# A change to a kernel

A Trainium2 kernel in raw Bass. Each change is traced through the code before it is run; then its result is given, and at the end why.

## The kernel

This version passes the check below. Parts that the changes do not touch are left out, as marked.

~~~python
from contextlib import ExitStack
import numpy as np
import concourse.bass as bass
from concourse import mybir
F32 = mybir.dt.float32
BF16 = mybir.dt.bfloat16
I32 = mybir.dt.int32
U32 = mybir.dt.uint32
ALU = mybir.AluOpType
ACT = mybir.ActivationFunctionType
AX = mybir.AxisListType.X
P = 128
BATCH, SEQ, D = 4, 1024, 256
TOKENS = BATCH * SEQ
TILES = TOKENS // P
KC = D // P
BT = 4
TB = BT * P
NB = TILES // BT
SEQ_TILES = SEQ // P
HEADS, HD = 16, 16
# ... lines 22 to 24 left out
def wait(eng, sem, value):
    if not isinstance(value, int) or value > 0:
        eng.wait_ge(sem, value)
# ... lines 28 to 44 left out
        self.psum = ctx.enter_context(nc.psum_tensor("banks", [P, 8, 512], F32))
# ... lines 46 to 58 left out
class Norm:
    def __init__(self, chip, s, name):
        self.chip, self.nc = chip, chip.nc
# ... lines 62 to 66 left out
    def measure(self, v, rows):
        nc = self.nc
        for k in range(BT):
            nc.vector.bn_stats(self.stats[:, k, :], rows(k))
        v.drain()
        for k in range(BT):
            last = nc.vector.bn_aggr(self.mean_var[:, k, :], self.stats[:, k, :])
        last.then_inc(self.var_ready, 1)
    def apply(self, v, rows, out, n):
        nc = self.nc
        wait(v, self.rstd_ready, n + 1)
        for k in range(BT):
            last = nc.vector.tensor_scalar(out(k), rows(k), self.mean_var[:, k, 0:1],
                                           self.rstd[:, k:k + 1], ALU.subtract, ALU.mult)
        return last
    def gpsimd(self, g, n):
        nc = self.nc
        wait(g, self.var_ready, n + 1)
        nc.gpsimd.tensor_tensor(self.rstd[:], self.mean_var[:, :, 1], self.chip.eps[:], ALU.add)
        g.drain()
        nc.gpsimd.tensor_tensor(self.rstd[:], self.rstd[:], self.chip.mhalf[:], ALU.pow)\
            .then_inc(self.rstd_ready, 1)
class PreNorm:
    def __init__(self, chip, s, source=None):
        self.chip, self.nc, self.source = chip, chip.nc, source
# ... lines 92 to 94 left out
        self.rows_ready = s.sem("rows_ready")
        self.turned = s.sem("turned")
        self.xt_ready = s.sem("xt_ready")
    def vector(self, v, n, rows_used=None):
        self.measure(v, n)
        self.apply(v, n, rows_used)
    def measure(self, v, n):
        if self.norm:
            self.norm.measure(v, lambda k: self.chip.x[:, n * BT + k, :])
    def apply(self, v, n, rows_used=None):
        wait(v, self.turned, n)
        if rows_used is not None:
            wait(v, rows_used, n)
        if self.source is None:
            last = self.norm.apply(v, lambda k: self.chip.x[:, n * BT + k, :],
                                   lambda k: self.rows[:, k, :], n)
        else:
            last = self.nc.vector.tensor_copy(self.rows[:], self.source[:, bass.ds(n * BT, BT), :])
        last.then_inc(self.rows_ready, 1)
    def gpsimd(self, g, n):
        if self.norm:
            self.norm.gpsimd(g, n)
    def tensor(self, pe, n):
        wait(pe, self.rows_ready, n + 1)
# ... lines 119 to 124 left out
    def scalar(self, act, n, parity, used, count):
        wait(act, self.turned, n + 1)
        wait(act, used, count)
        self.nc.scalar.copy(self.xt[:, parity], self.chip.psum[:, 0:KC, :]).then_inc(self.xt_ready, 1)
class PostNorm:
    def __init__(self, chip, s, bank, source=None, banks=()):
        self.chip, self.nc = chip, chip.nc
# ... lines 132 to 137 left out
        self.rows_ready = s.sem("post_rows_ready")
        self.added = s.sem("added")
    def vector(self, v, n, parity=0):
        self.measure(v, parity)
        self.apply(v, n, parity)
    def measure(self, v, parity=0):
        self.norm.measure(v, lambda k: self.outs[parity][:, k, :])
    def apply(self, v, n, parity=0):
        wait(v, self.added, n)
        self.norm.apply(v, lambda k: self.outs[parity][:, k, :], lambda k: self.rows[:, k, :], n)\
            .then_inc(self.rows_ready, 1)
    def gpsimd(self, g, n):
        self.norm.gpsimd(g, n)
        wait(g, self.rows_ready, n + 1)
        x = self.chip.x[:, bass.ds(n * BT, BT), :]
        self.nc.gpsimd.tensor_tensor(x, x, self.rows[:], ALU.add).then_inc(self.added, 1)
# ... lines 154 to 182 left out
def projection(chip, name, weight, bias=None, source=None, lora=None):
    nc = chip.nc
    with ExitStack() as ctx:
# ... lines 186 to 188 left out
        pre, post = PreNorm(chip, s, source), PostNorm(chip, s, 2, banks=(2, 4))
        loaded, weight_ready = s.sem("loaded"), s.sem("weight_ready")
        projected = s.sem("projected")
        if lora:
            down_t, down_aux, up_t, up_aux_t = lora
            dd, rank = down_t.shape
# ... lines 195 to 202 left out
        def _(sp):
            sp.dma_start(w[:], weight.rearrange("(c p) n -> p c n", p=P)).then_inc(loaded, 16)
            if bias is not None:
                sp.dma_start(b[:], bias).then_inc(loaded, 16)
# ... lines 207 to 210 left out
        def _(pe):
# ... lines 212 to 225 left out
            def step(n, parity, last_block=False):
                wait(pe, pre.xt_ready, n + 1)
                wait(pe, post.rows_ready, n - 1)
                for k in range(BT):
                    if k == BT // 2 and not last_block:
                        pre.tensor(pe, n + 1)
                    o = post.outs[parity][:, k, :]
                    for c in range(KC):
                        last = nc.tensor.matmul(o, pre.xt[:, parity, c, k * P:(k + 1) * P], w[:, c, :],
                                                start=(c == 0), stop=(c == KC - 1 and bias is None))
                    if bias is not None:
                        last = nc.tensor.matmul(o, chip.ones[0:1, :], b[:], start=False, stop=True)
                last.then_inc(projected, 1)
            paired(pe, NB, lambda n, par: step(n, par, isinstance(n, int) and n == NB - 1))
        @block.vector
        def _(v):
            if lora:
# ... lines 243 to 247 left out
                nc.vector.tensor_tensor(w[:], w[:], chip.psum[:, 6:8, 0:D], ALU.add).then_inc(weight_ready, 1)
            pre.vector(v, 0)
            pre.vector(v, 1)
            def step(n, parity):
                more = not (isinstance(n, int) and n >= NB - 2)
                if more:
                    pre.measure(v, n + 2)
                wait(v, projected, n + 1)
                post.measure(v, parity)
                if more:
                    pre.apply(v, n + 2)
                post.apply(v, n, parity)
# ... lines 260 to 264 left out
            def step(n, parity):
                if not (isinstance(n, int) and n >= NB - 2):
                    pre.gpsimd(g, n + 2)
                post.gpsimd(g, n)
            paired(g, NB, step)
        @block.scalar
        def _(act):
            pre.scalar(act, 0, 0, projected, 0)
            pre.scalar(act, 1, 1, projected, 0)
            def step(n, parity):
                if not (isinstance(n, int) and n >= NB - 2):
                    pre.scalar(act, n + 2, parity, projected, n + 1)
# ... lines 277 to 282 left out
    def vector(self, v, value, p=P):
        nc, rest, parts = self.nc, self.rest, self.parts
        nc.vector.tensor_copy(parts[0:p, 0], value)
        v.drain()
        nc.vector.tensor_tensor(rest[0:p], value, parts[0:p, 0], ALU.subtract)
        v.drain()
        nc.vector.tensor_copy(parts[0:p, 1], rest[0:p])
        v.drain()
        return nc.vector.tensor_tensor(parts[0:p, 2], rest[0:p], parts[0:p, 1], ALU.subtract)
def attention_inputs(chip, name, wq, wk, wv, scratch, v_sb, rope=None, scale=1.0):
    nc = chip.nc
    with ExitStack() as ctx:
        s = Scope(nc, ctx, name)
        w = s.sb("w", [P, 3, KC, D])
        pre = PreNorm(chip, s)
# ... lines 298 to 302 left out
        cut = [s.sem("q_cut"), s.sem("k_cut")]
# ... lines 304 to 318 left out
            def step(n, parity):
                for j in range(2):
                    wait(sp, cut[j], n + 1)
                    for part in range(3):
                        rows = scratch[j, part, :, bass.ds(n * TB, TB)]
                        for c in range(KC):
                            to = rows.rearrange("(h c e) t -> c h e t", c=KC, e=HD // KC)[c] if rope else \
                                rows[c * P:(c + 1) * P, :]
                            sp.dma_start(to, qk[j].parts[:, part, c * TB:(c + 1) * TB]).then_inc(stored[j], 16)
# ... lines 328 to 354 left out
        def _(act):
            pre.scalar(act, 0, 0, v_done, 0)
            pre.scalar(act, 1, 1, v_done, 0)
            def step(n, parity):
                wait(act, v_done, n + 1)
                nc.scalar.copy(v_sb[:, bass.ds(n * BT, BT), :, 0:HD],
                               v_bank.rearrange("p k (h d) -> p k h d", d=HD)).then_inc(v_used, 1)
                if not (isinstance(n, int) and n >= NB - 2):
                    pre.scalar(act, n + 2, parity, v_done, n + 1)
# ... lines 364 to 368 left out
            def step(n, parity):
                if not (isinstance(n, int) and n == NB - 1):
                    pre.gpsimd(g, n + 1)
            paired(g, NB, step)
        @block.vector
        def _(v):
# ... lines 375 to 377 left out
            def step(n, parity):
                if not (isinstance(n, int) and n == NB - 1):
                    pre.vector(v, n + 1)
                for j, done in ((0, q_done), (1, k_done)):
                    wait(v, done, n + 1)
                    if rope:
                        cs, sn = (t[:, parity * TB:(parity + 1) * TB] for t in (cos, sin))
                        re, im = banks[j][:, 0, :], banks[j][:, 1, :]
                        for o, (x1, y1, x2, y2, op) in enumerate(((re, cs, im, sn, ALU.subtract),
                                                                  (re, sn, im, cs, ALU.add))):
                            nc.vector.tensor_tensor(a[:], x1, y1, ALU.mult)
                            last = nc.vector.tensor_tensor(b[:], x2, y2, ALU.mult)
# ... lines 390 to 394 left out
                    else:
                        nc.vector.tensor_scalar(turned_qk[:], banks[j], scale if j == 0 else 1.0, None,
                                                ALU.mult).then_inc(used[j], 1)
# ... lines 398 to 401 left out
def attention_core(chip, name, scratch, v_sb, y, scale, bias=None):
# ... lines 403 to 408 left out
    with ExitStack() as ctx:
# ... lines 410 to 427 left out
        if bias:
            band = s.sb("band", [P, 2, 2, NEAR])
            far = bias[2]
# ... lines 431 to 441 left out
        def near(t):
            first = SEQ - (t + 2) * P
            lo = max(0, first)
            return lo, min(SEQ, first + NEAR), lo - first
        def pieces(t, half):
            lo, hi = half * 512, (half + 1) * 512
            if not bias:
# ... lines 449 to 454 left out
        def source(j, parts, head, batch):
            first, stride, count = parts
            part = D * TOKENS
            base = (j * 3 + first) * part + batch * SEQ
# ... lines 459 to 461 left out
        def _(sp):
            def load(head, b, first=False):
                it = head * BATCH + b
                if not first:
# ... lines 466 to 473 left out
            def load_band(head):
# ... lines 475 to 479 left out
                for j in range(2):
                    rows = bias[1 - j]
# ... lines 482 to 484 left out
            if bias:
# ... lines 486 to 488 left out
            if bias:
# ... lines 490 to 493 left out
            with sp.Fori(2, HEADS) as head:
                if bias:
# ... lines 496 to 498 left out
        def columns(row, lo, hi):
            if not bias:
# ... lines 501 to 569 left out
            def step(it, m, passes):
                for slot in range(16):
                    job = tile(it, m, slot, passes)
                    if job:
                        pass1(*job)
                    if slot in (2, 6) and "t" in passes:
                        turn(head_of(it - 2, 3), slot // 4)
                    if slot == 11 and "a" in passes:
                        rows(it + 1)
                    if "3" in passes:
                        pass3(it - 1, (m + 3) % 4, slot // 8, slot % 8)
                    if "2" in passes:
                        pass2(it, m, slot // 2, slot % 2)
            steps(pe, step)
        @block.vector
        def _(v):
# ... lines 586 to 589 left out
            if bias:
# ... lines 591 to 596 left out
            def maximum(item, b, t):
                if t == 0:
                    v.drain()
                    if bias and b == 0:
                        wait(v, band_ready, 32 * (head_of(item, b) + 1))
                wait(v, s1_ready, item * QT + t + 1)
                if not bias:
# ... lines 604 to 607 left out
                nc.vector.tensor_tensor(s1[:, lo:hi], s1[:, lo:hi], band_at(item, b, 0, at, hi - lo), ALU.add)
# ... lines 609 to 615 left out
            def add_bias(item, b, t, half):
                for kind, c0, c1 in pieces(t, half):
# ... lines 618 to 622 left out
                    nc.vector.tensor_tensor(part, part, band_at(item, b, 1, at + c0 - lo, c1 - c0), ALU.add)\
# ... lines 624 to 627 left out
            def cut_maximum(item, b):
                v.drain()
                if bias:
# ... lines 631 to 642 left out
                if bias:
# ... lines 644 to 651 left out
            def normalise(head, part):
                v.drain()
                wait(v, turned, 2 * head + part + 1)
                nc.vector.reciprocal(rsum[:], out[:, :, :, HD])
                v.drain()
                rows = y[:, :, bass.ds(head * HD, HD)].rearrange("p (b t) d -> p t b d", b=BATCH)
                nc.vector.tensor_tensor(rows[:, part * QT // 2:(part + 1) * QT // 2], out[:, :, :, 0:HD],
                                        rsum[:].unsqueeze(3).to_broadcast([P, QT // 2, BATCH, HD]),
                                        ALU.mult).then_inc(normed, 1)
            def step(it, m, passes):
                for slot in range(16):
                    if slot == 8 and "a" in passes:
                        cut_maximum(it + 1, (m + 1) % 4)
                    job = tile(it, m, slot, passes)
                    if job:
                        maximum(*job)
                    if slot in (4, 8) and "t" in passes:
                        normalise(head_of(it - 2, 3), slot // 8)
                    if slot == 12 and "2" in passes:
                        copy_v(it, m)
                    if bias and "2" in passes:
                        add_bias(it, m, slot // 2, slot % 2)
            steps(v, step)
        @block.scalar
        def _(act):
            act.wait_ge(oT_zeroed, 1)
            def exponential(item, b, t, half):
# ... lines 679 to 681 left out
                if bias and (t, half) in NEARS:
# ... lines 683 to 685 left out
                for kind, c0, c1 in mine:
                    add = {} if kind == 1 else {"bias": far_now[b % 2][:, 2 - kind:3 - kind]}
                    last = nc.scalar.activation(columns(probs[b % 2][:, t, :], c0, c1),
                                                s2[half][:, c0 - half * 512:c1 - half * 512],
                                                ACT.Exp, scale=scale, **add)
                last.then_inc(s2_used, 1)
            def evacuate(item, b, half):
# ... lines 693 to 695 left out
                nc.scalar.copy(turned_from[b * 32:b * 32 + HD + 1, half * 512:(half + 1) * 512],
                               outT[half][b * 32:b * 32 + HD + 1, :]).then_inc(evacuated, 1)
            def step(it, m, passes):
                for slot in range(16):
                    if "2" in passes:
                        exponential(it, m, slot // 2, slot % 2)
                    if slot in (9, 15) and "3" in passes:
                        evacuate(it - 1, (m + 3) % 4, slot // 10)
                    if slot == 12 and "a" in passes:
                        wait(act, row_turned, it + 2)
                        nc.scalar.copy(q_st[(m + 1) % 4][STACK:STACK + 2, :], row_bank[STACK:STACK + 2, :])\
                            .then_inc(row_ready, 1)
# ... lines 708 to 751 left out
def ternary_mlp(chip, name, w1, b1, w2, b2):
# ... lines 753 to 756 left out
    with ExitStack() as ctx:
# ... lines 758 to 763 left out
        pre, post = PreNorm(chip, s), PostNorm(chip, s, 2)
        loaded, summed, totals, ternary = s.sem("loaded"), s.sem("summed"), s.sem("totals"), s.sem("ternary")
        hid_ready, hid_used, projected = s.sem("hid_ready"), s.sem("hid_used"), s.sem("projected")
# ... lines 767 to 774 left out
        def _(pe):
# ... lines 776 to 780 left out
            def step(n, parity):
# ... lines 782 to 790 left out
                wait(pe, post.rows_ready, n)
                wait(pe, hid_used, (n + 1) * HT)
                for k in range(BT):
                    for j in range(HT):
                        nc.tensor.matmul(post.out[:, k, :], h[:, j, k * P:(k + 1) * P], wb[:, j, :],
                                         start=(j == 0), stop=False)
                    last = nc.tensor.matmul(post.out[:, k, :], chip.ones[0:1, :], bias2[:], start=False, stop=True)
                last.then_inc(projected, 1)
            paired(pe, NB, step)
        @block.vector
        def _(v):
            v.wait_ge(loaded, 64)
            for i, w in enumerate((wa, wb)):
                last = nc.vector.tensor_reduce(out=sums[:, i:i + 1], in_=w[:].rearrange("p a b -> p (a b)"),
                                               axis=AX, op=ALU.add, apply_absolute_value=True)
# ... lines 806 to 808 left out
            nc.vector.tensor_scalar(inv[:], chip.psum[:, 7, 0:2], 1.0 / (D * hidden), 1e-8, ALU.mult, ALU.max)
            v.drain()
            nc.vector.reciprocal(inv[:], inv[:])
            for i, w in enumerate((wa, wb)):
                flat = w[:].rearrange("p a b -> p (a b)")
                v.drain()
                nc.vector.tensor_scalar(t[:], flat, inv[:, i:i + 1], 1.0, ALU.mult, ALU.min)
                v.drain()
                nc.vector.tensor_scalar(t[:], t[:], -1.0, ROUND, ALU.max, ALU.add)
# ... lines 818 to 822 left out
                last = nc.vector.tensor_tensor(flat, flat, t[:], ALU.add)
            last.then_inc(ternary, 1)
            def step(n, parity):
                if not (isinstance(n, int) and n == NB - 1):
                    pre.vector(v, n + 1)
                wait(v, projected, n + 1)
                post.vector(v, n)
            paired(v, NB, step)
        @block.gpsimd
        def _(g):
            pre.gpsimd(g, 0)
            def step(n, parity):
                if not (isinstance(n, int) and n == NB - 1):
                    pre.gpsimd(g, n + 1)
                post.gpsimd(g, n)
            paired(g, NB, step)
        @block.scalar
        def _(act):
            act.wait_ge(loaded, 64)
            pre.scalar(act, 0, 0, projected, 0)
            def step(n, parity):
                if not (isinstance(n, int) and n == NB - 1):
                    pre.scalar(act, n + 1, 1 - parity, hid_ready, n * HT)
                wait(act, projected, n)
                for j in range(HT):
                    wait(act, hid_ready, n * HT + j + 1)
                    nc.scalar.activation(h[:, j, :], chip.psum[:, 4 + j % 4, :], ACT.Gelu,
                                         bias=bias1[:, j:j + 1]).then_inc(hid_used, 1)
            paired(act, NB, step)
def gated_mlp(chip, name, w1, w2, h1, h2, w3, scales, s3):
# ... lines 853 to 855 left out
    with ExitStack() as ctx:
# ... lines 857 to 865 left out
        pre, post = PreNorm(chip, s), PostNorm(chip, s, 2, source=scaled)
# ... lines 867 to 870 left out
        projected, out_read = s.sem("projected"), s.sem("out_read")
# ... lines 872 to 881 left out
        def _(pe):
            pre.tensor(pe, 0)
            pe.wait_ge(loaded, 64)
            def step(n, parity):
# ... lines 886 to 915 left out
                last.then_inc(projected, 1)
            paired(pe, NB, step)
        @block.scalar
        def _(act):
            act.wait_ge(loaded, 64)
            pre.scalar(act, 0, 0, projected, 0)
            def step(n, parity):
                for j in range(HT):
                    wait(act, pair_ready, n * HT + j + 1)
                    wait(act, pair_used, n * HT + j - 1)
                    nc.scalar.activation(gate[:, j % 2, :], chip.psum[:, 4 + 2 * (j % 2), :], ACT.Silu,
# ... lines 927 to 936 left out
        def _(v):
            v.wait_ge(loaded, 64)
            pre.vector(v, 0)
            def step(n, parity):
                v.drain()
                wait(v, projected, n)
                if not (isinstance(n, int) and n == 0):
                    output(n - 1)
                for j in range(HT):
                    wait(v, gate_ready, n * HT + j + 1)
                    nc.vector.scalar_tensor_tensor(out=ha[:, j, :], in0=chip.psum[:, 5 + 2 * (j % 2), :],
                                                   scalar=sc[:, 1, j:j + 1], in1=gate[:, j % 2, :],
                                                   op0=ALU.mult, op1=ALU.mult).then_inc(pair_used, 1)
                if not (isinstance(n, int) and n == NB - 1):
                    pre.vector(v, n + 1)
            def output(n):
                for k in range(BT):
                    last = nc.vector.tensor_tensor(scaled[:, k, :], out[:, k, :], so[:], ALU.mult)
                last.then_inc(out_read, 1)
                v.drain()
                post.vector(v, n)
            paired(v, NB, step)
            v.drain()
            v.wait_ge(projected, NB)
            output(NB - 1)
        @block.gpsimd
        def _(g):
            pre.gpsimd(g, 0)
            def step(n, parity):
                if not (isinstance(n, int) and n == 0):
                    post.gpsimd(g, n - 1)
                if not (isinstance(n, int) and n == NB - 1):
                    pre.gpsimd(g, n + 1)
            paired(g, NB, step)
            post.gpsimd(g, NB - 1)
def mixture(chip, name, gate_w, gate_b, w_up, wd, iota_row):
# ... lines 973 to 976 left out
    with ExitStack() as ctx:
# ... lines 978 to 986 left out
        pick = s.sb("pick", [P, BT, experts])
        share = s.sb("share", [P, BT, experts])
        gate, h = s.sb("gate", [P, 2, TB]), s.sb("h", [P, 2, TB])
        acc = s.sb("acc", [P, BT, D])
        pre, post = PreNorm(chip, s), PostNorm(chip, s, 2, source=acc)
# ... lines 992 to 1044 left out
        def _(act):
            act.wait_ge(loaded, 48)
            pre.scalar(act, 0, 0, scored, 0)
            def step(n, parity):
                wait(act, scored, n + 1)
                nc.scalar.activation(sigmoid[:], logits, ACT.Sigmoid).then_inc(score_ready, 1)
                for e in range(E):
                    p = (e + parity) % 2
                    wait(act, pair_ready, n * E + e + 1)
                    wait(act, h_ready, n * E + e - 1)
                    nc.scalar.activation(gate[:, p, :], chip.psum[:, 4 + 2 * p, :], ACT.Silu).then_inc(gate_ready, 1)
                    if e == 6 and not (isinstance(n, int) and n == NB - 1):
                        pre.scalar(act, n + 1, 1 - parity, out_ready, n * E)
            paired(act, NB, step)
        @block.vector
        def _(v):
            v.wait_ge(loaded, 48)
            pre.vector(v, 0)
            def choose(n):
# ... lines 1064 to 1072 left out
                nc.vector.tensor_tensor(total[:], best[:, :, 0], best[:, :, 1], ALU.add)
# ... lines 1074 to 1077 left out
                nc.vector.tensor_tensor(best[:, :, 0:2], best[:, :, 0:2],
                                        total[:].unsqueeze(2).to_broadcast([P, BT, 2]), ALU.mult)
                v.drain()
                for k in range(BT):
                    for o, i in ((share, 0), (pick, 1)):
                        nc.vector.tensor_scalar(o[:, k, :], iota[:], placef[:, k, i:i + 1], best[:, k, i:i + 1],
                                                ALU.is_equal, ALU.mult)
                v.drain()
                nc.vector.tensor_tensor(share[:], share[:], pick[:], ALU.add)
                v.drain()
            def step(n, parity):
                choose(n)
                def hidden_rows(e):
# ... lines 1091 to 1093 left out
                    nc.vector.tensor_tensor(h[:, p, :], chip.psum[:, 5 + 2 * p, :], gate[:, p, :], ALU.mult)\
                        .then_inc(h_ready, 1)
                def gather(e):
                    wait(v, out_ready, n * E + e + 1)
                    if e == 0:
                        nc.vector.tensor_tensor(acc[:], out, pre.rows[:], ALU.add).then_inc(out_used, 1)
                    else:
                        for k in range(BT):
                            last = nc.vector.scalar_tensor_tensor(
                                out=acc[:, k, :], in0=out[:, k, :], scalar=share[:, k, e - 1:e], in1=acc[:, k, :],
                                op0=ALU.mult, op1=ALU.add)
# ... lines 1105 to 1113 left out
                post.vector(v, n)
# ... lines 1115 to 1117 left out
        def _(g):
            pre.gpsimd(g, 0)
            def step(n, parity):
                if not (isinstance(n, int) and n == NB - 1):
                    pre.gpsimd(g, n + 1)
                post.gpsimd(g, n)
            paired(g, NB, step)
def windowed_inputs(chip, name, w_in, b_in, k_bias, v_bias, scratch, k_scratch, v_scratch, window):
# ... lines 1126 to 1128 left out
    with ExitStack() as ctx:
# ... lines 1130 to 1133 left out
        pre = PreNorm(chip, s)
# ... lines 1135 to 1146 left out
        def _(sp):
            sp.dma_start(w[:], w_in.rearrange("(c p) n -> p c n", p=P)).then_inc(loaded, 16)
# ... lines 1149 to 1189 left out
            def step(n, parity):
                if not (isinstance(n, int) and n == NB - 1):
                    pre.gpsimd(g, n + 1)
# ... lines 1193 to 1220 left out
        def _(act):
            pre.scalar(act, 0, 0, kv_done, 0)
            pre.scalar(act, 1, 1, kv_done, 0)
            def step(n, parity):
                wait(act, kv_done, n + 1)
                if not (isinstance(n, int) and n < 2):
                    pairs = n // 2 if isinstance(n, int) else (n - parity) // 2
                    wait(act, v_stored[parity], 16 * pairs)
                nc.scalar.copy(v_f[:, parity], v_bank).then_inc(v_ready, 1)
                if not (isinstance(n, int) and n >= NB - 2):
                    pre.scalar(act, n + 2, parity, kv_done, n + 1)
            paired(act, NB, step)
        @block.vector
        def _(v):
            v.wait_ge(loaded, 64)
            pre.vector(v, 0)
            def step(n, parity):
# ... lines 1238 to 1241 left out
                for c in range(KC):
                    last = nc.vector.tensor_scalar(q_f[:, c, :], q_bank[:, c, :], bq[:, c:c + 1], None, ALU.add)
# ... lines 1244 to 1248 left out
                nc.vector.tensor_scalar(k_f[:], k_bank, bk[:], None, ALU.add).then_inc(k_used, 1)
# ... lines 1250 to 1253 left out
def windowed_core(chip, name, scratch, k_scratch, v_scratch, y, window, band_mask):
# ... lines 1255 to 1260 left out
    UNITS = HEADS * BATCH * 2
    with ExitStack() as ctx:
# ... lines 1263 to 1283 left out
        def steps(eng, step):
            for n in range(-1, 9):
                step(n, n % 8)
            with eng.Fori(1, UNITS // 8 - 1) as i:
                for m in range(1, 9):
                    step(8 * i + m, m % 8)
            for n in range(UNITS - 7, UNITS + 1):
                step(n, n % 8)
        @block.sync
        def _(sp):
# ... lines 1294 to 1296 left out
            for g in range(GROUPS):
                row = 0
                for first, count in ((0, 3), (1, 2), (2, 1)):
                    sp.dma_start(k_st[row:row + count * HD, g].rearrange("p b t -> p (b t)"),
                                 bass.AP(tensor=k_scratch.tensor,
                                         offset=k_scratch.offset + first * part + g * HD * BATCH * padded,
# ... lines 1303 to 1305 left out
            def load(head, b, first=False):
                if not first:
# ... lines 1308 to 1320 left out
        def _(pe):
            pe.wait_ge(loaded, 16 * (2 + 3 * GROUPS))
            def step(n, m):
                known = isinstance(n, int)
                if not known or n + 1 < UNITS:
# ... lines 1326 to 1338 left out
                if not known or 0 <= n < UNITS:
# ... lines 1340 to 1363 left out
        def _(v):
            def step(n, m):
                known = isinstance(n, int)
                if not known or n + 1 < UNITS:
# ... lines 1368 to 1371 left out
                if not known or 0 <= n < UNITS:
# ... lines 1373 to 1376 left out
                if not known or n >= 1:
# ... lines 1378 to 1384 left out
                    nc.vector.tensor_tensor(y[:, t:t + BT, dims], out[par],
                                            inv[:].unsqueeze(2).to_broadcast([P, BT, HD]), ALU.mult)\
# ... lines 1387 to 1389 left out
        def _(act):
            def step(n, m):
                known = isinstance(n, int)
                if not known or 0 <= n < UNITS:
# ... lines 1394 to 1396 left out
                    nc.scalar.copy(near[par][:], near_bank).then_inc(near_ready, 1)
                if not known or n + 1 < UNITS:
# ... lines 1399 to 1402 left out
                    for k in range(BT):
                        last = nc.scalar.activation(probs[par][:, k, :], score[par][:, k, 0:KEYS], ACT.Exp,
                                                    bias=negmax[:, par, k:k + 1],
# ... lines 1406 to 1408 left out
def selective_scan(chip, name, a):
    nc = chip.nc
    inner, states = a["log"].shape[1] * P, a["log"].shape[2]
    CT = inner // P
    rank = a["w_dt"].shape[0]
    TAPS = a["taps"].shape[2]
    UNITS = states * CT
    with ExitStack() as ctx:
        s = Scope(nc, ctx, name)
        w_in, w_x = s.sb("w_in", [P, KC, 2 * inner]), s.sb("w_x", [P, CT, rank + 2 * states])
        w_dt, w_out = s.sb("w_dt", [rank, inner]), s.sb("w_out", [P, CT, D])
        taps, conv_b, dt_b, skip = (s.sb(n, [P, CT] + x) for n, x in
                                    (("taps", [TAPS]), ("conv_b", []), ("dt_b", []), ("skip", [])))
        decay = s.sb("decay", [P, CT, states])
        pick = s.sb("pick", [3 * 2 * states, 2 * states, P], BF16)
        part = s.sb("part", [P, 2, TB], BF16)
        part_rest = s.sb("part_rest", [P, TB])
        bc_parts = s.sb("bc_parts", [3 * 2 * states, TB], BF16)
        xc = s.sb("xc", [P, CT, TAPS - 1 + TB])
        zs, xs = s.sb("zs", [P, CT, TB]), s.sb("xs", [P, CT, TB])
        dt, u = s.sb("dt", [P, CT, TB]), s.sb("u", [P, CT, TB])
        t1, t2, t3 = (s.sb(f"t{i}", [P, CT, TB]) for i in (1, 2, 3))
        x_dbl = s.sb("x_dbl", [rank + 2 * states, TB])
# ... lines 1432 to 1438 stand in the diff
        xp_done, x_dbl_ready, dtp_done = s.sem("xp_done"), s.sem("x_dbl_ready"), s.sem("dtp_done")
        abs_ready, one_ready, ln_ready, u_ready = (s.sem(n) for n in ("abs_ready", "one_ready", "ln_ready", "u_ready"))
        bc_done, bc_ready = s.sem("bc_done"), s.sem("bc_ready")
        da_ready, dbx_ready, h_ready, hc_ready, hc_used = (s.sem(n) for n in (
# ... lines 1443 to 1448 stand in the diff
        def _(sp):
            for t, src in ((w_in, a["w_in"].rearrange("(c p) n -> p c n", p=P)),
                           (w_x, a["w_x"].rearrange("(c p) n -> p c n", p=P)), (w_dt, a["w_dt"]),
                           (w_out, a["w_out"].rearrange("(c p) n -> p c n", p=P)), (taps, a["taps"]),
                           (conv_b, a["conv_b"]), (dt_b, a["dt_b"]), (skip, a["skip"]), (decay, a["log"])):
                sp.dma_start(t[:], src).then_inc(loaded, 16)
        @block.gpsimd
        def _(g):
# ... lines 1457 to 1462 stand in the diff
                    if m == 0:
                        wait(g, bc_ready, n * states + st + 1)
# ... lines 1465 to 1510 stand in the diff
                        spread(st + 1)
                    wait(pe, hc_ready, n * UNITS + k + 1)
# ... lines 1513 to 1526 stand in the diff
            nc.scalar.activation(decay[:], decay[:], ACT.Exp).then_inc(decay_exp, 1)
            pre.scalar(act, 0, 0, projected, 0)
# ... lines 1529 to 1546 stand in the diff
                nc.scalar.activation(dt[:], t3[:], ACT.Ln).then_inc(ln_ready, 1)
# ... lines 1548 to 1554 stand in the diff
                    st, m = divmod(k, CT)
                    if m == 2 and st + 1 < states:
                        copy_bc(st + 1)
                    wait(act, h_ready, n * UNITS + k - 1)
                    nc.scalar.activation(da[:, k % 2], dt[:, m], ACT.Exp, scale=decay[:, m, st:st + 1])\
                        .then_inc(da_ready, 1)
                if not (isinstance(n, int) and n == NB - 1):
                    pre.scalar(act, n + 1, 1 - parity, projected, 0)
            paired(act, NB, step)
        @block.vector
        def _(v):
            v.wait_ge(loaded, 144)
            nc.vector.tensor_scalar(decay[:], decay[:], 80.0, None, ALU.min).then_inc(decay_ready, 1)
            for i in range(3):
                at = i * 2 * states
                nc.vector.tensor_copy(pick[at:at + 2 * states],
                                      chip.ident[at:at + 2 * states, at:at + 2 * states].unsqueeze(2)
                                      .to_broadcast([2 * states, 2 * states, P]))
            pre.vector(v, 0)
# ... lines 1574 to 1596 stand in the diff
                nc.vector.tensor_copy(part[bc_rows, 0], x_dbl[bc_rows])
                v.drain()
                nc.vector.tensor_tensor(part_rest[bc_rows], x_dbl[bc_rows], part[bc_rows, 0], ALU.subtract)
                nc.vector.tensor_copy(bc_parts[0:2 * states], part[bc_rows, 0])
                v.drain()
                nc.vector.tensor_copy(part[bc_rows, 1], part_rest[bc_rows])
                v.drain()
                nc.vector.tensor_copy(bc_parts[2 * states:4 * states], part[bc_rows, 1])
                nc.vector.tensor_tensor(bc_parts[4 * states:6 * states], part_rest[bc_rows], part[bc_rows, 1],
                                        ALU.subtract).then_inc(parts_ready, 1)
# ... lines 1607 to 1613 stand in the diff
                v.drain()
                nc.vector.tensor_tensor(t2[:], u[:], t2[:], ALU.subtract)
                v.drain()
                wait(v, ln_ready, n + 1)
                nc.vector.tensor_tensor(dt[:], dt[:], t2[:], ALU.add)
                v.drain()
                nc.vector.tensor_tensor(u[:], dt[:], xs[:], ALU.mult).then_inc(u_ready, 1)
                def scan(k):
                    st, m = divmod(k, CT)
                    wait(v, da_ready, n * UNITS + k + 1)
                    wait(v, dbx_ready, n * UNITS + k + 1)
                    start = carry[:, st, m:m + 1] if parity else 0.0
                    nc.vector.tensor_tensor_scan(out=h[:, k % 2], data0=da[:, k % 2], data1=dbx[:, k % 2],
                                                 initial=start, op0=ALU.mult, op1=ALU.add).then_inc(h_ready, 1)
                def times_c(k):
                    st, m = divmod(k, CT)
                    wait(v, h_ready, n * UNITS + k + 1)
                    if parity == 0:
                        nc.vector.tensor_copy(carry[:, st, m:m + 1], h[:, k % 2, TB - 1:TB])
                    wait(v, hc_used, n * UNITS + k - 1)
                    nc.vector.tensor_tensor(hc[:, k % 2], h[:, k % 2], bc[:, st % 2, 1], ALU.mult)\
                        .then_inc(hc_ready, 1)
                scan(0)
                for k in range(UNITS):
                    if k + 1 < UNITS:
                        if k:
# ... lines 1640 to 1656 stand in the diff
        chip = Chip(nc, ctx)
        load_tokens(chip, a["x"])
        scratch = nc.dram_tensor("qk_parts", (2, 3, D, TOKENS), BF16).ap()
        if "L0_attn" in PHASES:
            with ExitStack() as own:
                y = own.enter_context(nc.sbuf_tensor("l0_y", [P, TILES, D], F32))
                with ExitStack() as inner:
                    v_sb = inner.enter_context(nc.sbuf_tensor("l0_v", [P, TILES, HEADS, HD + 1], F32))
                    attention_inputs(chip, "l0q", a["l0_wq"], a["l0_wk"], a["l0_wv"], scratch, v_sb,
                                     rope=(a["rope_cos"], a["rope_sin"]))
                    attention_core(chip, "l0s", scratch, v_sb, y, HD ** -0.5)
                projection(chip, "l0o", a["l0_wo"], source=y)
        if "L0_ffn" in PHASES:
            projection(chip, "l0f", a["l0f_w"], a["l0f_b"],
                       lora=(a["l0f_down"], a["l0f_down_aux"], a["l0f_up"], a["l0f_up_aux"]))
        if "L1_attn" in PHASES:
            window = 64
            padded = SEQ + window
            k_scratch = nc.dram_tensor("k_parts", (3, 2 * HD, BATCH, padded), BF16).ap()
            v_scratch = nc.dram_tensor("v_padded", (BATCH, -(-padded // P) * P, 2 * HD), F32).ap()
            with ExitStack() as own:
                y = own.enter_context(nc.sbuf_tensor("l1_y", [P, TILES, D], F32))
                windowed_inputs(chip, "l1q", a["l1_w"], a["l1_bq"], a["l1_bk"], a["l1_bv"], scratch,
# ... lines 1680 to 1689 left out
        if "L3_attn" in PHASES:
            tables = nc.dram_tensor("bias_tables", (2, HEADS, 2 * SEQ), F32).ap()
            with ExitStack() as own:
                y = own.enter_context(nc.sbuf_tensor("l3_y", [P, TILES, D], F32))
                with ExitStack() as inner:
# ... lines 1695 to 1699 left out
                    attention_core(chip, "l3s", scratch, v_sb, y, 1.0, bias=(tables[0], tables[1], far))
# ... lines 1701 to 1762 left out
~~~

## The check

Each version is built for the chip and then run in the instruction-level simulator with its race detector on. The run must end, and the outputs must be finite and agree with the reference within bounds. A version can fail by a data race, a semaphore race, a deadlock, NaN or inf, wrong values, a read of memory that it has not written, or a refusal by the build. The simulator fills memory that was never written with NaN and refuses most reads of bytes that still belong to an earlier tile. The race detector takes semaphore waits and drains, with what follows from them, as order. Queue order serves between TensorE's matmuls and transposes, except in the row-tile case below; on another engine it does not order a compute instruction's write after an earlier compute instruction's read, whatever the distance. It also counts as data races, when nothing orders them, two engines on one PSUM bank and 32-partition quadrant, reads included; two matmuls from different row tiles of one tiling mode into one bank and quadrant; and two Pool instructions in which different Q7 cores both read or both write the same 16 partitions, the cores being counted from each operand's start partition. A wait on an engine's compute instruction covers its earlier compute instructions. Most reads of SBUF or PSUM bytes last written under another tensor's name are refused, padding included.

## Change 1, to the kernel above

~~~diff
--- before.py
+++ after.py
@@ -1432,7 +1432,7 @@
         bc = s.sb("bc", [P, 2, 2, TB])
         da, dbx, h, hc = (s.sb(n, [P, 2, TB]) for n in ("da", "dbx", "h", "hc"))
         carry = s.sb("carry", [P, states, CT])
-        pre, post = PreNorm(chip, s), PostNorm(chip, s, 2)
+        pre, post = PreNorm(chip, s), PostNorm(chip, s, 4)
         loaded, decay_ready, decay_exp = s.sem("loaded"), s.sem("decay_ready"), s.sem("decay_exp")
         in_done, in_used = s.sem("in_done"), s.sem("in_used")
         conv_ready, xs_ready = s.sem("conv_ready"), s.sem("xs_ready")
@@ -1443,6 +1443,7 @@
             "da_ready", "dbx_ready", "h_ready", "hc_ready", "hc_used"))
         parts_ready = s.sem("parts_ready")
         y_ready, projected = s.sem("y_ready"), s.sem("projected")
+        low = chip.psum[:, 0:4, :]
         acc = chip.psum[:, 4:8, :]
         block = ctx.enter_context(nc.Block())
         @block.sync
@@ -1457,6 +1458,8 @@
             nc.gpsimd.memset(xc[:, :, 0:TAPS - 1], 0.0)
             pre.gpsimd(g, 0)
             def step(n, parity):
+                if not (isinstance(n, int) and n == 0):
+                    post.gpsimd(g, n - 1)
                 wait(g, u_ready, n + 1)
                 for k in range(UNITS):
                     st, m = divmod(k, CT)
@@ -1465,46 +1468,57 @@
                     wait(g, h_ready, n * UNITS + k - 1)
                     nc.gpsimd.tensor_tensor(dbx[:, k % 2], u[:, m], bc[:, st % 2, 0], ALU.mult)\
                         .then_inc(dbx_ready, 1)
-                if not (isinstance(n, int) and n == NB - 1):
-                    pre.gpsimd(g, n + 1)
-                post.gpsimd(g, n)
+                    if k == UNITS // 2 and not (isinstance(n, int) and n == NB - 1):
+                        pre.gpsimd(g, n + 1)
             paired(g, NB, step)
+            post.gpsimd(g, NB - 1)
         @block.tensor
         def _(pe):
             pe.wait_ge(loaded, 144)
             pre.tensor(pe, 0)
-            def step(n, parity):
+            def outputs(n):
+                wait(pe, y_ready, n + 1)
+                for k in range(BT):
+                    for m in range(CT):
+                        last = nc.tensor.matmul(post.out[:, k, :], t1[:, m, k * P:(k + 1) * P], w_out[:, m, :],
+                                                start=(m == 0), stop=(m == CT - 1))
+                last.then_inc(projected, 1)
+            def step(n, parity):
+                first = isinstance(n, int) and n == 0
                 wait(pe, pre.xt_ready, n + 1)
-                wait(pe, y_ready, n)
+                wait(pe, bc_ready, n * states)
                 for m in range(2 * CT):
+                    if m == CT and not first:
+                        outputs(n - 1)
                     if m >= CT:
                         wait(pe, in_used, n * 2 * CT + m - CT + 1)
                     for c in range(KC):
-                        last = nc.tensor.matmul(acc[:, m % CT, :], w_in[:, c, m * P:(m + 1) * P],
+                        last = nc.tensor.matmul(low[:, m % CT, :], w_in[:, c, m * P:(m + 1) * P],
                                                 pre.xt[:, parity, c, :], start=(c == 0), stop=(c == KC - 1))
                     last.then_inc(in_done, 1)
                 wait(pe, xs_ready, n + 1)
                 for m in range(CT):
-                    last = nc.tensor.matmul(chip.psum[0:rank + 2 * states, 0, :], w_x[:, m, :], xs[:, m, :],
+                    last = nc.tensor.matmul(acc[0:rank + 2 * states, 2, :], w_x[:, m, :], xs[:, m, :],
                                             start=(m == 0), stop=(m == CT - 1))
                 last.then_inc(xp_done, 1)
                 wait(pe, x_dbl_ready, n + 1)
                 wait(pe, in_used, (n + 1) * 2 * CT)
                 for m in range(CT):
-                    last = nc.tensor.matmul(acc[:, m, :], w_dt[:, m * P:(m + 1) * P], x_dbl[0:rank, :],
+                    last = nc.tensor.matmul(low[:, m, :], w_dt[:, m * P:(m + 1) * P], x_dbl[0:rank, :],
                                             start=True, stop=True)
                 last.then_inc(dtp_done, 1)
-                wait(pe, post.rows_ready, n)
-                wait(pe, parts_ready, n + 1)
                 def spread(st):
-                    wait(pe, bc_ready, n * states + st)
+                    if st > 1:
+                        wait(pe, bc_ready, n * states + st - 1)
                     for i in range(2):
-                        last = nc.tensor.matmul(chip.psum[:, 2 + i, :], pick[:, i * states + st, :], bc_parts[:],
+                        last = nc.tensor.matmul(low[:, 2 * (st % 2) + i, :], pick[:, i * states + st, :], bc_parts[:],
                                                 start=True, stop=True)
                     last.then_inc(bc_done, 1)
+                wait(pe, parts_ready, n + 1)
+                wait(pe, u_ready, n + 1)
                 spread(0)
                 spread(1)
-                wait(pe, u_ready, n + 1)
+                wait(pe, post.rows_ready, n)
                 for k in range(UNITS):
                     st, m = divmod(k, CT)
                     if m == 0 and 0 < st < states - 1:
@@ -1513,14 +1527,10 @@
                     nc.tensor.matmul(acc[:, m, :], chip.ident[:], hc[:, k % 2], start=(st == 0),
                                      stop=(st == states - 1)).then_inc(hc_used, 1)
                 if not (isinstance(n, int) and n == NB - 1):
+                    wait(pe, bc_ready, (n + 1) * states)
                     pre.tensor(pe, n + 1)
-                wait(pe, y_ready, n + 1)
-                for k in range(BT):
-                    for m in range(CT):
-                        last = nc.tensor.matmul(post.out[:, k, :], t1[:, m, k * P:(k + 1) * P], w_out[:, m, :],
-                                                start=(m == 0), stop=(m == CT - 1))
-                last.then_inc(projected, 1)
             paired(pe, NB, step)
+            outputs(NB - 1)
         @block.scalar
         def _(act):
             act.wait_ge(decay_ready, 1)
@@ -1529,18 +1539,20 @@
             def step(n, parity):
                 wait(act, conv_ready, n)
                 for m in range(2 * CT):
+                    if m == CT:
+                        wait(act, y_ready, n)
                     wait(act, in_done, n * 2 * CT + m + 1)
                     if m < CT:
-                        nc.scalar.copy(xc[:, m, TAPS - 1:], acc[:, m, :]).then_inc(in_used, 1)
+                        nc.scalar.copy(xc[:, m, TAPS - 1:], low[:, m, :]).then_inc(in_used, 1)
                     else:
-                        nc.scalar.activation(zs[:, m - CT, :], acc[:, m - CT, :], ACT.Silu).then_inc(in_used, 1)
+                        nc.scalar.activation(zs[:, m - CT, :], low[:, m - CT, :], ACT.Silu).then_inc(in_used, 1)
                 wait(act, conv_ready, n + 1)
-                nc.scalar.activation(xs[:], t1[:], ACT.Silu).then_inc(xs_ready, 1)
+                nc.scalar.activation(xs[:], t3[:], ACT.Silu).then_inc(xs_ready, 1)
                 wait(act, xp_done, n + 1)
-                nc.scalar.copy(x_dbl[:], chip.psum[0:rank + 2 * states, 0, :]).then_inc(x_dbl_ready, 1)
+                nc.scalar.copy(x_dbl[:], acc[0:rank + 2 * states, 2, :]).then_inc(x_dbl_ready, 1)
                 wait(act, dtp_done, n + 1)
                 for m in range(CT):
-                    nc.scalar.activation(t2[:, m, :], acc[:, m, :], ACT.Abs, bias=dt_b[:, m:m + 1])
+                    nc.scalar.activation(t2[:, m, :], low[:, m, :], ACT.Abs, bias=dt_b[:, m:m + 1])
                 act.drain()
                 nc.scalar.activation(t2[:], t2[:], ACT.Exp, scale=-1.0).then_inc(abs_ready, 1)
                 wait(act, one_ready, n + 1)
@@ -1548,7 +1560,7 @@
                 def copy_bc(st):
                     wait(act, bc_done, n * states + st + 1)
                     wait(act, hc_ready, n * UNITS + (st - 1) * CT)
-                    nc.scalar.copy(bc[:, st % 2], chip.psum[:, 2:4, :]).then_inc(bc_ready, 1)
+                    nc.scalar.copy(bc[:, st % 2], low[:, 2 * (st % 2):2 * (st % 2) + 2, :]).then_inc(bc_ready, 1)
                 copy_bc(0)
                 wait(act, u_ready, n + 1)
                 for k in range(UNITS):
@@ -1574,23 +1586,38 @@
             v.wait_ge(decay_exp, 1)
             nc.vector.tensor_scalar(decay[:], decay[:], -1.0, None, ALU.mult)
             v.drain()
-            def step(n, parity):
+            def gated(n):
+                wait(v, hc_used, (n + 1) * UNITS)
+                for m in range(CT):
+                    nc.vector.scalar_tensor_tensor(out=t1[:, m, :], in0=xs[:, m, :], scalar=skip[:, m:m + 1],
+                                                   in1=acc[:, m, :], op0=ALU.mult, op1=ALU.add)
+                v.drain()
+                nc.vector.tensor_tensor(t1[:], t1[:], zs[:], ALU.mult).then_inc(y_ready, 1)
+            def normalise(n):
+                wait(v, projected, n + 1)
+                post.vector(v, n)
+            def step(n, parity):
+                first = isinstance(n, int) and n == 0
+                if not first:
+                    gated(n - 1)
                 v.drain()
                 wait(v, in_used, n * 2 * CT + CT)
                 for j in range(TAPS):
                     for m in range(CT):
                         x = xc[:, m, j:j + TB]
                         if j == 0:
-                            nc.vector.tensor_scalar(t1[:, m, :], x, taps[:, m, 0:1], conv_b[:, m:m + 1],
+                            nc.vector.tensor_scalar(t3[:, m, :], x, taps[:, m, 0:1], conv_b[:, m:m + 1],
                                                     ALU.mult, ALU.add)
                         else:
-                            last = nc.vector.scalar_tensor_tensor(out=t1[:, m, :], in0=x, scalar=taps[:, m, j:j + 1],
-                                                                  in1=t1[:, m, :], op0=ALU.mult, op1=ALU.add)
+                            last = nc.vector.scalar_tensor_tensor(out=t3[:, m, :], in0=x, scalar=taps[:, m, j:j + 1],
+                                                                  in1=t3[:, m, :], op0=ALU.mult, op1=ALU.add)
                     v.drain()
                 if parity == 0:
                     nc.vector.tensor_copy(xc[:, :, 0:TAPS - 1], xc[:, :, TB:TB + TAPS - 1]).then_inc(conv_ready, 1)
                 else:
                     nc.vector.memset(xc[:, :, 0:TAPS - 1], 0.0).then_inc(conv_ready, 1)
+                if not first:
+                    normalise(n - 1)
                 bc_rows = slice(rank, rank + 2 * states)
                 v.drain()
                 wait(v, x_dbl_ready, n + 1)
@@ -1607,7 +1634,7 @@
                 wait(v, abs_ready, n + 1)
                 nc.vector.tensor_scalar(t3[:], t2[:], 1.0, None, ALU.add).then_inc(one_ready, 1)
                 for m in range(CT):
-                    nc.vector.tensor_scalar(u[:, m, :], acc[:, m, :], dt_b[:, m:m + 1], 0.0, ALU.add, ALU.max)
+                    nc.vector.tensor_scalar(u[:, m, :], low[:, m, :], dt_b[:, m:m + 1], 0.0, ALU.add, ALU.max)
                 v.drain()
                 nc.vector.scalar_tensor_tensor(out=t2[:], in0=t3[:], scalar=-1.0, in1=t2[:], op0=ALU.add,
                                                op1=ALU.subtract)
@@ -1640,17 +1667,14 @@
                             wait(v, hc_ready, n * UNITS + k)
                         scan(k + 1)
                     times_c(k)
-                if not (isinstance(n, int) and n == NB - 1):
-                    pre.vector(v, n + 1)
-                wait(v, hc_used, (n + 1) * UNITS)
-                for m in range(CT):
-                    nc.vector.scalar_tensor_tensor(out=t1[:, m, :], in0=xs[:, m, :], scalar=skip[:, m:m + 1],
-                                                   in1=acc[:, m, :], op0=ALU.mult, op1=ALU.add)
-                v.drain()
-                nc.vector.tensor_tensor(t1[:], t1[:], zs[:], ALU.mult).then_inc(y_ready, 1)
-                wait(v, projected, n + 1)
-                post.vector(v, n)
+                    if not (isinstance(n, int) and n == NB - 1):
+                        if k == UNITS // 2:
+                            pre.measure(v, n + 1)
+                        if k == UNITS // 2 + 4:
+                            pre.apply(v, n + 1)
             paired(v, NB, step)
+            gated(NB - 1)
+            normalise(NB - 1)
 PHASES = ["L0_attn", "L0_ffn", "L1_attn", "L1_ffn", "L2_attn", "L2_ffn", "L3_attn", "L3_ffn"]
 def build(nc, a, out):
     with ExitStack() as ctx:
~~~

### Trace

1. Hunks in order.
- `post` moves from bank 2 to bank 4; `low = chip.psum[:, 0:4, :]` is added beside `acc` (banks 4 to 7).
- Pool: `post.gpsimd(g, n - 1)` moves to the head of the step. `pre.gpsimd(g, n + 1)` moves inside the `k` loop at `k == UNITS // 2`. A last `post.gpsimd` follows the loop.
- TensorE: `outputs(n - 1)` runs inside the next step at `m == CT`. The in, dt and spread matmuls use `low`; the x_dbl product uses `acc` bank 6. Waits on `bc_ready`, `u_ready`, `rows_ready` and `y_ready` move.
- ScalarE: reads `low`, reads `t3` for `xs`, reads `acc[..., 2, :]` for `x_dbl`, and waits for `y_ready` at `m == CT`.
- VectorE: `gated` and `normalise` are deferred by one step, the convolution goes to `t3`, and `u` reads `low`. `pre.measure` runs at `k == UNITS // 2` and `pre.apply` four units later.

2. Sizes. `low` has four banks indexed by `m % CT`. `bc_parts` has `3 * 2 * states` partitions, so states is at most 21. The call that sets the shapes is left out; CT = 4 and states = 16 give UNITS = 64 and `UNITS // 2` = 32. Any even UNITS above 2 also has a unit `UNITS // 2 + 1` for the lookahead.

3. Banks 0 to 3 in step n. The in matmuls write `low[:, 0..3]` after `wait(pe, pre.xt_ready, n + 1)`, which covers ScalarE's read of the transposes in banks 0 and 1, and after `wait(pe, bc_ready, n * states)`, which covers the last `copy_bc` reads of step n-1. The second half, m = 4 to 7, waits for `in_used` 8n+1 to 8n+4, the matching bank evacuations. The dt matmuls wait for `(n + 1) * 2 * CT` = 8n+8. This closes.

4. Do ScalarE and VectorE meet in one bank of `low`? ScalarE's Abs reads banks 0 to 3, then drains and increments `abs_ready` on the Exp. VectorE reads the same banks for `u` only after `wait(v, abs_ready, n + 1)`. The spreads write after `wait(pe, u_ready, n + 1)`, and `u_ready` follows VectorE's drained reads. Closed.

5. Spread slots. `spread(0)` fills banks 0 and 1, `spread(1)` banks 2 and 3. At st = 1 the loop issues `spread(2)`, which waits for `bc_ready` 16n+1, so `copy_bc(0)` has left banks 0 and 1. In a middle trip, `spread(9)` waits for 16n+8, covering copy 7, the previous owner of banks 2 and 3. Before `pre.tensor(pe, n + 1)` the wait is `(n + 1) * states`, all copies. Closed.

6. Banks 4 to 7. `outputs(n - 1)` writes banks 4 and 5 after `y_ready` n, and `gated(n - 1)` has read `acc` by then. Bank 6 receives x_dbl after that same wait in queue order; ScalarE's read is covered by `x_dbl_ready`. The accumulation into banks 4 and 5 follows `wait(pe, post.rows_ready, n)`, after `normalise(n - 1)` has read them. Closed as far as the printed lines go.

7. Buffers `t1`, `t3`, `zs`, `xs`. `t3` is written by the convolution and read by ScalarE's Silu; VectorE rewrites it after `abs_ready`, which covers that Silu. The next convolution comes after VectorE has waited for `ln_ready`, which covers Ln's read. `zs` is rewritten after `wait(act, y_ready, n)`, and `xs` after `conv_ready` n+1, which VectorE increments after `gated(n - 1)`. Closed.

8. Pool against VectorE in the scan, step 0. Pool's body per unit is `wait(g, h_ready, n * UNITS + k - 1)`, then the product with `.then_inc(dbx_ready, 1)`, then the new `if k == UNITS // 2 ...: pre.gpsimd(g, n + 1)`. That call reaches `wait(g, var_ready, n + 1)` with n replaced by 1, so it needs `var_ready` 2.
VectorE's body per unit is: `scan(k + 1)`, `times_c(k)`, then at `k == UNITS // 2`, `pre.measure(v, n + 1)`.
Does `scan(k + 1)` at that unit need a product that Pool has not yet issued?

9. Numbers. Pool, k = 0: `dbx_ready` 1. k = 1: `dbx_ready` 2. k = 32: waits for `h_ready` 31, issues product 32, `dbx_ready` reaches 33. Pool then enters `pre.gpsimd(g, 1)` and waits for `var_ready` 2. The only increment of the pre-norm's `var_ready` so far is the one in `pre.vector(v, 0)`, value 1.
VectorE, loop k = 31: `scan(32)` waits for `dbx_ready` 33, met; `times_c(31)` follows. Loop k = 32: it waits for `hc_ready` 32, then `scan(33)` executes `wait(v, dbx_ready, n * UNITS + k + 1)` with k = 33, which is 34. Product 33 stands behind Pool's `var_ready` wait, so the value stays 33.
The increment to `var_ready` 2 is in `pre.measure(v, 1)`, which VectorE issues after `scan(33)` and `times_c(32)`. Each engine waits for what the other issues later.

10. Can anything else release it? `Norm.measure` is the only printed incrementer of `var_ready`, and `dbx_ready` is incremented only by Pool's product. `Norm.__init__` is partly left out, but the semaphore is made per norm with a `name`, and the post-norm's `measure` does not run in step 0 because `normalise` is guarded by `not first`. Pool's wait therefore stays unmet even if the names were shared. The guard `not (isinstance(n, int) and n == NB - 1)` admits step 0, since NB = 8. ScalarE (da 33 needs `h_ready` 32) and TensorE (`hc_ready`) offer no path to either increment; they stop behind VectorE. The lookahead `scan(k + 1)` makes this hold for any UNITS with `UNITS // 2 + 1 < UNITS` whose scan gets as far as unit `UNITS // 2`, so the exact assumed sizes do not decide it.

11. Remaining places. `pre.apply` at k = 36 waits for `rstd_ready` 2 and `turned` 1; the first depends on the same blocked Pool call, the second is met early. The tail calls `outputs(NB - 1)`, `gated(NB - 1)`, `normalise(NB - 1)` and `post.gpsimd(g, NB - 1)` match each other in count, but are never reached.

12. Weighing. Steps 3 to 7 show no unordered access before unit 32 of step 0. Steps 8 to 10 show a certain circular wait there: Pool holds product 33 until `var_ready` 2, and VectorE holds the measurement until `dbx_ready` 34. The Trainium skill's overview page says each engine runs its own instruction stream and synchronises through semaphores, so neither queue passes its wait. The forecast is a hang in the first block's scan.

Verdict before the run: it deadlocks (chance of passing: 2 in 100).

### Result

The version deadlocked.

~~~text
DeadlockException: Deadlock detected!
simulate(): machine quiescent with 51 timeline(s) still parked — deadlock:
  core 0 I-11603: parked on SemWait { wait: SyncWait { sync_type: semaphore, id: 220, ant_name: Some("l2s_pre_var_ready"), wait_mode: sem_ge_imm, wait_value: Some(2), wait_reg: None }, receive_overhead_ns: 35 }
  core 0 I-12948: parked on SemWait { wait: SyncWait { sync_type: semaphore, id: 248, ant_name: Some("l2s_hc_ready"), wait_mode: sem_ge_imm, wait_value: Some(33), wait_reg: None }, receive_overhead_ns: 29 }
  core 0 I-14734: parked on SemWait { wait: SyncWait { sync_type: semaphore, id: 247, ant_name: Some("l2s_h_ready"), wait_mode: sem_ge_imm, wait_value: Some(34), wait_reg: None }, receive_overhead_ns: 8 }
[cut]
~~~

## Trying a fix

Steps 8 to 10 found this: `l2s_pre_var_ready` at 2 is Pool's wait. `l2s_hc_ready` 33 and `l2s_h_ready` 34 need `scan(33)`, held on `dbx_ready` 34. Pool must issue product 33 before that wait; moving its call one unit later supplies it. The message is cut.

~~~diff
--- before.py
+++ after.py
@@ -1469,5 +1469,5 @@
                     nc.gpsimd.tensor_tensor(dbx[:, k % 2], u[:, m], bc[:, st % 2, 0], ALU.mult)\
                         .then_inc(dbx_ready, 1)
-                    if k == UNITS // 2 and not (isinstance(n, int) and n == NB - 1):
+                    if k == UNITS // 2 + 1 and not (isinstance(n, int) and n == NB - 1):
                         pre.gpsimd(g, n + 1)
             paired(g, NB, step)
~~~

Product 33 needs only `h_ready` 32, so `dbx_ready` reaches 34 before Pool waits for `var_ready`. VectorE then finishes `scan(33)` and `times_c(32)` and measures; `pre.apply` at unit 36 finds Pool's result coming after product 33, with no circle left. Counts and memory are unchanged. The risk is a race in the moved banks or buffers, or in left-out lines, that the hang had hidden; the printed orderings close. Chance of passing: 87 in 100.

The patched version passed the check.

The run confirms that the hang is gone and that nothing the check tests stood behind it; the patched version was not run on a chip. The patch cures the fault: product `UNITS // 2 + 1` now precedes Pool's wait. It gives up one unit of the pre-norm's earlier start on Pool and keeps the rest of the change. By the same waits, calling `pre.measure` at `k == UNITS // 2 - 1` on VectorE, with Pool's call left where change 1 put it, would also break the circle; that was not run.

## Why change 1 failed

Each engine issues its stream in order, so a wait holds back everything behind it; two engines that each wait for an increment behind the other's wait cannot go on. The rule follows from the waits in the code. Before the change, Pool called `pre.gpsimd(g, n + 1)` after all products of the step, so it owed the scan nothing. A chip would hang too, since the overview page says engines synchronise only through semaphores.

The trace in hindsight. The forecast was right. Steps 8 and 9 decided it, with step 10 ruling out any other release; all three hold. Step 2 assumed CT = 4 and states = 16, because the shapes are left out; the parked values confirm `UNITS // 2` = 32, though not CT and states separately. Step 10's left-out part of `Norm.__init__` is answered by the semaphore's name in the message. The deadlocked run did not test the bank and buffer closures of steps 3 to 7 past the stop. The patched version shares those lines and passed in the simulator.

To carry over. When a blocking call is moved into a loop on one engine, run the partner engine's lookahead by hand at that trip: the products it needs before it raises the awaited semaphore must already be issued ahead of the call.
